# Layer tail split in halves across ScalarE and VectorE, with a new PSUM layout, paced weight loads, reordered start-up work and clock-keeping matmuls

A Trainium2 kernel in raw Bass, reviewed for correctness before it was run.

## The reference

~~~python
import numpy as np
import jax
import jax.numpy as jnp
def _softmax(x, axis=-1):
    return jax.nn.softmax(x, axis=axis)
def _gelu(x):
    return jax.nn.gelu(x, approximate=True)
def _silu(x):
    return jax.nn.silu(x)
def _sigmoid(x):
    return jax.nn.sigmoid(x)
def _layernorm(x, axis=-1, eps=1e-05):
    m = jnp.mean(x, axis=axis, keepdims=True)
    v = jnp.var(x, axis=axis, keepdims=True)
    return (x - m) / jnp.sqrt(v + eps)
def _scatter_add(tgt, idx, src, axis=0):
    return tgt.at[idx].add(src)
def _segment_sum(src, seg, n):
    return jax.ops.segment_sum(src, seg, n)
kernel_name = 'mk_dlrm_tower_d1_rec_r8_9e8956'
def setup_inputs(seed: int=0):
    np.random.seed(seed)
    _w = jnp.asarray
    def _rec_inputs():
        import jax
        import jax.numpy as jnp
        _tk = jax.random.key(seed)
        dense_ctx = jax.random.normal(jax.random.fold_in(_tk, 190), (512, 16), jnp.float32)
        ids = jnp.stack([jax.random.randint(jax.random.fold_in(_tk, 200 + f), (512,), 0, v, jnp.int32) for f, v in enumerate([1000, 1000, 125000, 1250, 1000, 12500, 1250, 1250, 1000, 12500, 1000, 1250, 1250, 1250, 1000, 1000, 1000, 1000, 12500, 12500, 1000, 1250, 1250, 1250, 12500, 12500, 1000])], axis=1)
        tbl_0 = 0.05 * jax.random.normal(jax.random.fold_in(_tk, 500 + 0), (1000, 128), jnp.float32)
        tbl_1 = 0.05 * jax.random.normal(jax.random.fold_in(_tk, 500 + 1), (1000, 128), jnp.float32)
        tbl_2 = 0.05 * jax.random.normal(jax.random.fold_in(_tk, 500 + 2), (125000, 128), jnp.float32)
        tbl_3 = 0.05 * jax.random.normal(jax.random.fold_in(_tk, 500 + 3), (1250, 128), jnp.float32)
        tbl_4 = 0.05 * jax.random.normal(jax.random.fold_in(_tk, 500 + 4), (1000, 128), jnp.float32)
        tbl_5 = 0.05 * jax.random.normal(jax.random.fold_in(_tk, 500 + 5), (12500, 128), jnp.float32)
        tbl_6 = 0.05 * jax.random.normal(jax.random.fold_in(_tk, 500 + 6), (1250, 128), jnp.float32)
        tbl_7 = 0.05 * jax.random.normal(jax.random.fold_in(_tk, 500 + 7), (1250, 128), jnp.float32)
        tbl_8 = 0.05 * jax.random.normal(jax.random.fold_in(_tk, 500 + 8), (1000, 128), jnp.float32)
        tbl_9 = 0.05 * jax.random.normal(jax.random.fold_in(_tk, 500 + 9), (12500, 128), jnp.float32)
        tbl_10 = 0.05 * jax.random.normal(jax.random.fold_in(_tk, 500 + 10), (1000, 128), jnp.float32)
        tbl_11 = 0.05 * jax.random.normal(jax.random.fold_in(_tk, 500 + 11), (1250, 128), jnp.float32)
        tbl_12 = 0.05 * jax.random.normal(jax.random.fold_in(_tk, 500 + 12), (1250, 128), jnp.float32)
        tbl_13 = 0.05 * jax.random.normal(jax.random.fold_in(_tk, 500 + 13), (1250, 128), jnp.float32)
        tbl_14 = 0.05 * jax.random.normal(jax.random.fold_in(_tk, 500 + 14), (1000, 128), jnp.float32)
        tbl_15 = 0.05 * jax.random.normal(jax.random.fold_in(_tk, 500 + 15), (1000, 128), jnp.float32)
        tbl_16 = 0.05 * jax.random.normal(jax.random.fold_in(_tk, 500 + 16), (1000, 128), jnp.float32)
        tbl_17 = 0.05 * jax.random.normal(jax.random.fold_in(_tk, 500 + 17), (1000, 128), jnp.float32)
        tbl_18 = 0.05 * jax.random.normal(jax.random.fold_in(_tk, 500 + 18), (12500, 128), jnp.float32)
        tbl_19 = 0.05 * jax.random.normal(jax.random.fold_in(_tk, 500 + 19), (12500, 128), jnp.float32)
        tbl_20 = 0.05 * jax.random.normal(jax.random.fold_in(_tk, 500 + 20), (1000, 128), jnp.float32)
        tbl_21 = 0.05 * jax.random.normal(jax.random.fold_in(_tk, 500 + 21), (1250, 128), jnp.float32)
        tbl_22 = 0.05 * jax.random.normal(jax.random.fold_in(_tk, 500 + 22), (1250, 128), jnp.float32)
        tbl_23 = 0.05 * jax.random.normal(jax.random.fold_in(_tk, 500 + 23), (1250, 128), jnp.float32)
        tbl_24 = 0.05 * jax.random.normal(jax.random.fold_in(_tk, 500 + 24), (12500, 128), jnp.float32)
        tbl_25 = 0.05 * jax.random.normal(jax.random.fold_in(_tk, 500 + 25), (12500, 128), jnp.float32)
        tbl_26 = 0.05 * jax.random.normal(jax.random.fold_in(_tk, 500 + 26), (1000, 128), jnp.float32)
        _rk = jax.random.fold_in(_tk, 7)
        W_top1 = 0.0161733 * jax.random.normal(jax.random.fold_in(_tk, 801), (3823, 512), jnp.float32)
        W_top2 = 0.0441942 * jax.random.normal(jax.random.fold_in(_tk, 802), (512, 256), jnp.float32)
        W_top3 = 0.0625 * jax.random.normal(jax.random.fold_in(_tk, 803), (256, 1), jnp.float32)
        b_top1 = jnp.zeros((512,), jnp.float32)
        b_top2 = jnp.zeros((256,), jnp.float32)
        return (dense_ctx, ids, tbl_0, tbl_1, tbl_2, tbl_3, tbl_4, tbl_5, tbl_6, tbl_7, tbl_8, tbl_9, tbl_10, tbl_11, tbl_12, tbl_13, tbl_14, tbl_15, tbl_16, tbl_17, tbl_18, tbl_19, tbl_20, tbl_21, tbl_22, tbl_23, tbl_24, tbl_25, tbl_26, W_top1, b_top1, W_top2, b_top2, W_top3)
    dense_ctx, ids, tbl_0, tbl_1, tbl_2, tbl_3, tbl_4, tbl_5, tbl_6, tbl_7, tbl_8, tbl_9, tbl_10, tbl_11, tbl_12, tbl_13, tbl_14, tbl_15, tbl_16, tbl_17, tbl_18, tbl_19, tbl_20, tbl_21, tbl_22, tbl_23, tbl_24, tbl_25, tbl_26, W_top1, b_top1, W_top2, b_top2, W_top3 = _rec_inputs()
    def _L0_rec_setup():
        import jax, jax.numpy as jnp
        import numpy as np
        NUM_FEATURES = 27
        FEATURE_DIM = 128
        BATCH = 2048
        _TRIU_I, _TRIU_J = np.triu_indices(NUM_FEATURES, k=1)
        key = jax.random.key(seed)
        embeddings = jax.random.normal(key, (BATCH, NUM_FEATURES, FEATURE_DIM), dtype=jnp.float32)
        return {'embeddings': embeddings}
    _L0_rec_all = _L0_rec_setup()
    _L0_rec_in = {k: v for k, v in _L0_rec_all.items() if k in ()}
    del _L0_rec_all
    return {'dense_ctx': dense_ctx, 'ids': ids, 'tbl_0': tbl_0, 'tbl_1': tbl_1, 'tbl_2': tbl_2, 'tbl_3': tbl_3, 'tbl_4': tbl_4, 'tbl_5': tbl_5, 'tbl_6': tbl_6, 'tbl_7': tbl_7, 'tbl_8': tbl_8, 'tbl_9': tbl_9, 'tbl_10': tbl_10, 'tbl_11': tbl_11, 'tbl_12': tbl_12, 'tbl_13': tbl_13, 'tbl_14': tbl_14, 'tbl_15': tbl_15, 'tbl_16': tbl_16, 'tbl_17': tbl_17, 'tbl_18': tbl_18, 'tbl_19': tbl_19, 'tbl_20': tbl_20, 'tbl_21': tbl_21, 'tbl_22': tbl_22, 'tbl_23': tbl_23, 'tbl_24': tbl_24, 'tbl_25': tbl_25, 'tbl_26': tbl_26, 'W_top1': W_top1, 'b_top1': b_top1, 'W_top2': W_top2, 'b_top2': b_top2, 'W_top3': W_top3}
def reference(dense_ctx, ids, tbl_0, tbl_1, tbl_2, tbl_3, tbl_4, tbl_5, tbl_6, tbl_7, tbl_8, tbl_9, tbl_10, tbl_11, tbl_12, tbl_13, tbl_14, tbl_15, tbl_16, tbl_17, tbl_18, tbl_19, tbl_20, tbl_21, tbl_22, tbl_23, tbl_24, tbl_25, tbl_26, W_top1, b_top1, W_top2, b_top2, W_top3):
    import jax
    import jax.numpy as jnp
    def _L0_rec_ref(embeddings):
        import jax, jax.numpy as jnp
        import numpy as np
        NUM_FEATURES = 27
        FEATURE_DIM = 128
        BATCH = 2048
        _TRIU_I, _TRIU_J = np.triu_indices(NUM_FEATURES, k=1)
        B = embeddings.shape[0]
        interactions = jnp.einsum('bfd,bgd->bfg', embeddings, embeddings)
        flat_interactions = interactions[:, _TRIU_I, _TRIU_J]
        flat_embeddings = embeddings.reshape(B, -1)
        return jnp.concatenate([flat_embeddings, flat_interactions], axis=1)
    e = jnp.stack([tbl_0[ids[:, 0]], tbl_1[ids[:, 1]], tbl_2[ids[:, 2]], tbl_3[ids[:, 3]], tbl_4[ids[:, 4]], tbl_5[ids[:, 5]], tbl_6[ids[:, 6]], tbl_7[ids[:, 7]], tbl_8[ids[:, 8]], tbl_9[ids[:, 9]], tbl_10[ids[:, 10]], tbl_11[ids[:, 11]], tbl_12[ids[:, 12]], tbl_13[ids[:, 13]], tbl_14[ids[:, 14]], tbl_15[ids[:, 15]], tbl_16[ids[:, 16]], tbl_17[ids[:, 17]], tbl_18[ids[:, 18]], tbl_19[ids[:, 19]], tbl_20[ids[:, 20]], tbl_21[ids[:, 21]], tbl_22[ids[:, 22]], tbl_23[ids[:, 23]], tbl_24[ids[:, 24]], tbl_25[ids[:, 25]], tbl_26[ids[:, 26]]], axis=1)
    z = _L0_rec_ref(e)
    z = z.reshape(z.shape[0], -1)
    h = jnp.concatenate([z, dense_ctx], axis=1)
    h = jnp.maximum(h @ W_top1 + b_top1, 0.0)
    h = jnp.maximum(h @ W_top2 + b_top2, 0.0)
    y = h @ W_top3
    return y
_drawn_inputs = setup_inputs
def setup_inputs(seed=0):
    import zlib
    import numpy as np
    out = dict(_drawn_inputs(seed))
    spreads = {'b_top1': (0.0, 0.1), 'b_top2': (0.0, 0.1)}
    factors = {}
    for name, (base, spread) in spreads.items():
        noise = np.random.default_rng([zlib.crc32(name.encode()), seed]).standard_normal(out[name].shape)
        drawn = base * np.exp(spread * noise) if base else spread * noise
        out[name] = jnp.asarray(drawn.astype(out[name].dtype))
    for name, factor in factors.items():
        out[name] = (out[name] * factor).astype(out[name].dtype)
    return out
~~~

## The kernel before

This version passed the check below.

~~~python
import concourse.bass as bass
from concourse import mybir
from contextlib import ExitStack
def dlrm_tower(nc, dense_ctx, ids, tables, W_top1, b_top1, W_top2, b_top2, W_top3, y_out):
    f32, f32r, i32 = mybir.dt.float32, mybir.dt.float32r, mybir.dt.int32
    ALU = mybir.AluOpType
    ACT = mybir.ActivationFunctionType
    P = 128
    B, F = ids.shape
    D = tables[0].shape[1]
    CTX = dense_ctx.shape[1]
    H1, H2 = W_top2.shape
    NT = B // P
    QF = 4
    NQ = -(-F // QF)
    RING = 14
    SPG = 4
    ROWS = P // SPG
    FM = F + F % 2
    NG = P // SPG
    GP = 8
    PG = NG // GP
    GSTEP = 256
    CI = -(-(F + 1) // 4)
    CTX_AT = 3 * ROWS
    STAGE = 10
    PER_DMA = 2
    PAIR0 = F * D
    CTX0 = PAIR0 + F * (F - 1) // 2
    HC = H1 // P
    MC = H2 // P
    assert B == NT * P and D == P and CTX < ROWS and H1 == 512 and F == 4 * CI - 1 and F <= ROWS
    def pair_row(f):
        return PAIR0 + f * (F - 1) - f * (f - 1) // 2
    def place(f):
        return divmod(f, CI)
    def quad_features(q):
        return range(QF * q, min(QF * q + QF, F))
    ctx = ExitStack()
    with ctx:
        def sb(name, shape, dt):
            return ctx.enter_context(nc.sbuf_tensor(name, shape, dt))
        def sem(name):
            return ctx.enter_context(nc.semaphore(name))
        w_hi = sb("w_hi", [P, F, H1], f32r)
        w_lo = sb("w_lo", [P, F, H1], f32r)
        w_pairs = sb("w_pairs", [P, CI, H1], f32)
        e = sb("e", [P, 2, 2, P, ROWS], f32r)
        x = sb("x", [P, CI, P], f32)
        rows = sb("rows", [P, RING, D], f32)
        stage = sb("stage", [P, STAGE, H1], f32)
        h1 = stage[:, 0, :]
        h1T = stage[:, 0, :].rearrange("p (c b) -> p c b", c=HC)
        h2T = stage[:, 0, 0:MC * P].rearrange("p (m b) -> p m b", m=MC)
        y_row = stage[0:1, 0, MC * P:MC * P + P]
        w2 = stage[:, 1:3, :].rearrange("p a (c n) -> p (a c) n", n=H2)
        y = stage[:, 3:10, :].rearrange("p a n -> p (a n)").rearrange("p (g m) -> p g m", m=SPG * FM)
        ids_sb = sb("ids_sb", [P, NT, F], i32)
        ctx_sb = sb("ctx_sb", [P, NT, CTX], f32)
        b2 = sb("b2", [P, MC], f32)
        w3 = sb("w3", [P, MC], f32)
        ident = sb("ident", [P, P], f32)
        h1_ps = [ctx.enter_context(nc.psum_tensor(f"h1_ps{i}", [P, H1], f32)) for i in range(2)]
        tp_ps = [ctx.enter_context(nc.psum_tensor(f"tp_ps{i}", [P, QF, P], f32)) for i in range(2)]
        gram_ps = ctx.enter_context(nc.psum_tensor("gram_ps", [P, 4 * 512], f32))
        h1T_ps = gram_ps[:, 0:HC * P]
        h2_ps = gram_ps[:, 512:512 + MC * P].rearrange("p (m b) -> p m b", m=MC)
        y_ps = gram_ps[0:1, 1024:1024 + P]
        ids0_loaded = sem("ids0_loaded")
        ids_loaded = sem("ids_loaded")
        ctx_loaded = sem("ctx_loaded")
        ident_zeroed = sem("ident_zeroed")
        ident_ready = sem("ident_ready")
        pads_ready = sem("pads_ready")
        rows_landed = [sem(f"rows_landed{i}") for i in range(RING)]
        w_landed = [sem(f"w_landed{i}") for i in range(STAGE // PER_DMA)]
        pairs_zeroed = sem("pairs_zeroed")
        pairs_loaded = sem("pairs_loaded")
        w_hi_ready = sem("w_hi_ready")
        w_lo_ready = sem("w_lo_ready")
        small_loaded = sem("small_loaded")
        transposed = sem("transposed")
        e_hi_ready = sem("e_hi_ready")
        e_lo_ready = sem("e_lo_ready")
        gram_done = sem("gram_done")
        half_a_ready = sem("half_a_ready")
        y_sum_ready = sem("y_sum_ready")
        x_act_ready = sem("x_act_ready")
        x_dve_ready = sem("x_dve_ready")
        h1_done = sem("h1_done")
        h1_ready = sem("h1_ready")
        h1_transposed = sem("h1_transposed")
        h1T_ready = sem("h1T_ready")
        h2_done = sem("h2_done")
        h2_ready = sem("h2_ready")
        y_done = sem("y_done")
        y_ready = sem("y_ready")
        y_stored = sem("y_stored")
        def tile_e(part, t, f0, f1):
            return e[:, t % 2, part, :, f0:f1].rearrange("p b f -> p f b")
        def w_sem(c):
            return w_landed[c % STAGE // PER_DMA]
        def w_count(c):
            return 16 * (c // STAGE + 1)
        def gram_view(part, b):
            banks = gram_ps[:, part % 2 * PG * GSTEP:(part % 2 + 1) * PG * GSTEP]
            return banks.rearrange("p (g m) -> p g m", m=GSTEP)[:, :, b * SPG * FM:(b + 1) * SPG * FM]
        def moves(classes):
            for s in classes:
                for q in range(4):
                    n = min(CI, F - CI * q)
                    to = x[ROWS * q:ROWS * q + F, 0:n, :].rearrange("p c (g s) -> p c g s", s=SPG)
                    at = s * FM + CI * q
                    yield to[:, :, :, s], y[ROWS * s:ROWS * s + F, :, at:at + n].rearrange("p g c -> p c g")
        def pair_weight_loads():
            for f in range(F - 1):
                q, c = place(f)
                yield w_pairs[ROWS * q + f + 1:ROWS * q + F, c, :], W_top1[pair_row(f):pair_row(f) + F - 1 - f, :]
            for q in range(4):
                f = 0
                while f < min(CI * (q + 1), F) - 1:
                    g0, g1 = max(CI * q, f + 1), min(CI * (q + 1), F)
                    c = place(g0)[1]
                    at = pair_row(f) + g0 - f - 1
                    if f + 1 < g0 and f + 2 < CI * q + 1:
                        step = pair_row(f + 1) - pair_row(f) - 1
                        src = W_top1[at:at + 2 * step, :].rearrange("(a c) n -> a c n", a=2)[:, 0:g1 - g0, :]
                        yield w_pairs[ROWS * q + f:ROWS * q + f + 2, c:c + g1 - g0, :], src
                        f += 2
                    else:
                        src = W_top1[at:at + g1 - g0, :].rearrange("(a c) n -> a c n", a=1)
                        yield w_pairs[ROWS * q + f:ROWS * q + f + 1, c:c + g1 - g0, :], src
                        f += 1
            yield w_pairs[CTX_AT:CTX_AT + CTX, CI - 1, :], W_top1[CTX0:CTX0 + CTX, :]
            yield w_pairs[CTX_AT + CTX:CTX_AT + CTX + 1, CI - 1, :], b_top1.rearrange("(a n) -> a n", a=1)
        GRAM_BEFORE_QUAD = {1: (0, 1, 2, 3), 2: (4, 5), 3: (6, 7)}
        N_PAIR_LOADS = len(list(pair_weight_loads()))
        block = ctx.enter_context(nc.Block())
        @block.sync
        def _(sp):
            ids_v = ids.rearrange("(t p) f -> p t f", p=P)
            sp.dma_start(ids_sb[:, 0, :], ids_v[:, 0, :]).then_inc(ids0_loaded, 16)
            pair_loads = list(pair_weight_loads())
            n_pair_loads = len(pair_loads)
            for c in range(0, F, PER_DMA):
                n = min(PER_DMA, F - c)
                if c >= STAGE:
                    sp.wait_ge(w_lo_ready, c + n - STAGE)
                sp.dma_start(stage[:, c % STAGE:c % STAGE + n, :],
                             W_top1[c * D:(c + n) * D, :].rearrange("(c p) n -> p c n", p=P)).then_inc(w_sem(c), 16)
                if c == 0:
                    sp.dma_start(ids_sb[:, 1:NT, :], ids_v[:, 1:NT, :]).then_inc(ids_loaded, 16)
                    sp.dma_start(ctx_sb[:, :, :], dense_ctx.rearrange("(t p) f -> p t f", p=P)).then_inc(ctx_loaded, 16)
                if c >= STAGE - PER_DMA:
                    if c == STAGE - PER_DMA:
                        sp.wait_ge(pairs_zeroed, 1)
                    for _ in range(3):
                        dst, src = pair_loads.pop(0)
                        sp.dma_start(dst, src).then_inc(pairs_loaded, 16)
            for dst, src in pair_loads:
                sp.dma_start(dst, src).then_inc(pairs_loaded, 16)
            assert n_pair_loads == N_PAIR_LOADS
            sp.wait_ge(w_lo_ready, F)
            sp.dma_start(w2, W_top2.rearrange("(c p) n -> p c n", p=P)).then_inc(small_loaded, 16)
            with nc.allow_non_contiguous_dma(reason="256 values"):
                sp.dma_start(b2[:, :], b_top2.rearrange("(m p) -> p m", p=P)).then_inc(small_loaded, 16)
                sp.dma_start(w3[:, :], W_top3.rearrange("(m p) o -> p (m o)", p=P)).then_inc(small_loaded, 16)
            for t in range(NT):
                sp.wait_ge(y_ready, t + 1)
                sp.dma_start(y_out[t * P:(t + 1) * P, :].rearrange("p o -> o p"), y_row).then_inc(y_stored, 16)
            sp.wait_ge(y_stored, 16 * NT)
        @block.gpsimd
        def _(pool):
            nc.gpsimd.memset(ident[:, :], 0.0).then_inc(ident_zeroed, 1)
            pool.wait_ge(ident_zeroed, 1)
            nc.gpsimd.affine_select(out=ident[:, :], in_=ident[:, :], compare_op=ALU.not_equal, fill=1.0,
                                    base=0, pattern=[[-1, P]], channel_multiplier=1).then_inc(ident_ready, 1)
            for k in range(NT * NQ):
                t, q = divmod(k, NQ)
                if k == 0:
                    pool.wait_ge(ids0_loaded, 16)
                if k == NQ:
                    pool.wait_ge(ids_loaded, 16)
                for f in quad_features(q):
                    n = t * F + f
                    if n >= RING:
                        old_t, old_f = divmod(n - RING, F)
                        pool.wait_ge(transposed, old_t * NQ + old_f // QF + 1)
                    nc.gpsimd.indirect_dma_start(
                        rows[:, n % RING, :], None, tables[f],
                        bass.IndirectOffsetOnAxis(ids_sb[:, t, f:f + 1], 0)).then_inc(rows_landed[n % RING], 16)
        @block.scalar
        def _(act):
            def split_w(c):
                act.wait_ge(w_sem(c), w_count(c))
                nc.scalar.activation(w_hi[:, c, :], stage[:, c % STAGE, :], ACT.Copy).then_inc(w_hi_ready, 1)
            def split_e(t, q):
                k = t * NQ + q
                fs = quad_features(q)
                if t == 0:
                    for c in fs:
                        split_w(c)
                if q == 0 and t >= 2:
                    act.wait_ge(gram_done, GP * (t - 1))
                act.wait_ge(transposed, k + 1)
                last = nc.scalar.activation(tile_e(0, t, fs[0], fs[-1] + 1), tp_ps[k % 2][:, 0:len(fs), :], ACT.Copy)
                if q == NQ - 1:
                    if t == 0:
                        act.wait_ge(pads_ready, 6)
                    else:
                        act.wait_ge(h1_done, t)
                    last = nc.scalar.activation(x[CTX_AT:CTX_AT + CTX, CI - 1, :],
                                                tp_ps[k % 2][0:CTX, QF - 1, :], ACT.Copy)
                last.then_inc(e_hi_ready, 1)
            def half_a(t, part):
                act.wait_ge(gram_done, GP * t + part + 1)
                if part == 0 and t == 0:
                    act.wait_ge(w_lo_ready, F)
                if part == 0 and t >= 1:
                    act.wait_ge(x_dve_ready, t)
                nc.scalar.activation(y[:, part * PG:(part + 1) * PG, :], gram_view(part, 0), ACT.Copy,
                                     scale=0.5).then_inc(half_a_ready, 1)
            def move_x(t):
                act.wait_ge(y_sum_ready, GP * (t + 1))
                if t >= 1:
                    act.wait_ge(h1_done, t)
                for dst, src in moves(range(0, SPG // 2)):
                    last = nc.scalar.activation(dst, src, ACT.Copy)
                last.then_inc(x_act_ready, 1)
            def relu_h1(t):
                act.wait_ge(h1_done, t + 1)
                if t == 0:
                    act.wait_ge(w_lo_ready, F)
                else:
                    act.wait_ge(y_stored, 16 * t)
                nc.scalar.activation(h1, h1_ps[t % 2][:, :], ACT.Relu).then_inc(h1_ready, 1)
            def relu_h2(t):
                act.wait_ge(h2_done, t + 1)
                if t == 0:
                    act.wait_ge(small_loaded, 48)
                for m in range(MC):
                    last = nc.scalar.activation(h2T[:, m, :], h2_ps[:, m, :], ACT.Relu, bias=b2[:, m:m + 1])
                last.then_inc(h2_ready, 1)
            split_e(0, 0)
            for t in range(NT + 1):
                for q in range(1, 4):
                    for part in GRAM_BEFORE_QUAD[q]:
                        if t >= 1:
                            half_a(t - 1, part)
                    if q == 3 and t >= 1:
                        move_x(t - 1)
                    if t < NT:
                        split_e(t, q)
                if t < NT:
                    split_e(t, 4)
                if t >= 1:
                    relu_h1(t - 1)
                if t < NT:
                    split_e(t, 5)
                    split_e(t, 6)
                if t >= 1:
                    relu_h2(t - 1)
                if t + 1 < NT:
                    split_e(t + 1, 0)
        @block.vector
        def _(dve):
            def split_w(c):
                dve.wait_ge(w_hi_ready, c + 1)
                nc.vector.tensor_tensor(w_lo[:, c, :], stage[:, c % STAGE, :], w_hi[:, c, :],
                                        ALU.subtract).then_inc(w_lo_ready, 1)
            def split_e(t, q):
                k = t * NQ + q
                fs = quad_features(q)
                if t == 0:
                    for c in fs:
                        split_w(c)
                dve.wait_ge(e_hi_ready, k + 1)
                nc.vector.tensor_tensor(tile_e(1, t, fs[0], fs[-1] + 1), tp_ps[k % 2][:, 0:len(fs), :],
                                        tile_e(0, t, fs[0], fs[-1] + 1), ALU.subtract).then_inc(e_lo_ready, 1)
            def add_b(t, part):
                dve.wait_ge(half_a_ready, GP * t + part + 1)
                sums = y[:, part * PG:(part + 1) * PG, :]
                nc.vector.tensor_tensor(sums, sums, gram_view(part, 1), ALU.add).then_inc(y_sum_ready, 1)
            def move_x(t):
                dve.wait_ge(y_sum_ready, GP * (t + 1))
                if t >= 1:
                    dve.wait_ge(h1_done, t)
                for dst, src in moves(range(SPG // 2, SPG)):
                    last = nc.vector.tensor_copy(dst, src)
                last.then_inc(x_dve_ready, 1)
            def copy_h1T(t):
                dve.wait_ge(h1_transposed, t + 1)
                nc.vector.tensor_copy(h1T, h1T_ps.rearrange("p (c b) -> p c b", c=HC)).then_inc(h1T_ready, 1)
            def copy_y(t):
                dve.wait_ge(y_done, t + 1)
                nc.vector.tensor_copy(y_row, y_ps).then_inc(y_ready, 1)
            def zero_unused():
                nc.vector.memset(w_pairs[:, :, :], 0.0).then_inc(pairs_zeroed, 1)
                for i in range(2):
                    for part in range(2):
                        nc.vector.memset(e[:, i, part, :, F:ROWS].bitcast(f32), 0.0).then_inc(pads_ready, 1)
                nc.vector.memset(x[:, :, :], 0.0).then_inc(pads_ready, 1)
                dve.wait_ge(pads_ready, 5)
                nc.vector.memset(x[CTX_AT:P, CI - 1, :], 1.0).then_inc(pads_ready, 1)
            split_e(0, 0)
            zero_unused()
            for t in range(NT + 1):
                for q in range(1, 4):
                    for part in GRAM_BEFORE_QUAD[q]:
                        if t >= 1:
                            add_b(t - 1, part)
                    if q == 3 and t >= 1:
                        move_x(t - 1)
                    if t < NT:
                        split_e(t, q)
                if t < NT:
                    split_e(t, 4)
                if t < NT:
                    split_e(t, 5)
                if t >= 1:
                    copy_h1T(t - 1)
                if t < NT:
                    split_e(t, 6)
                if t >= 1:
                    copy_y(t - 1)
                if t + 1 < NT:
                    split_e(t + 1, 0)
        @block.tensor
        def _(pe):
            def transposes(t, q):
                k = t * NQ + q
                if k == 0:
                    pe.wait_ge(ident_ready, 1)
                if k >= 2:
                    pe.wait_ge(e_lo_ready, k - 1)
                for i, f in enumerate(quad_features(q)):
                    n = t * F + f
                    pe.wait_ge(rows_landed[n % RING], 16 * (n // RING + 1))
                    last = nc.tensor.transpose(tp_ps[k % 2][:, i, :], rows[:, n % RING, :], ident[:, :])
                if q == NQ - 1:
                    if t == 0:
                        pe.wait_ge(ctx_loaded, 16)
                    last = nc.tensor.transpose(tp_ps[k % 2][0:CTX, QF - 1, :], ctx_sb[:, t, :], ident[:, :])
                last.then_inc(transposed, 1)
            def embeddings_h1(t, q, first=0, end=QF):
                if q == 0 and first == 0 and t >= 2:
                    pe.wait_ge(h1_ready, t - 1)
                pe.wait_ge(e_lo_ready, t * NQ + q + 1)
                for f in quad_features(q)[first:end]:
                    if t == 0:
                        pe.wait_ge(w_lo_ready, f + 1)
                    out, hi, lo = h1_ps[t % 2][:, :], e[:, t % 2, 0, :, f], e[:, t % 2, 1, :, f]
                    nc.tensor.matmul(out, hi, w_hi[:, f, :], start=f == 0, stop=False)
                    nc.tensor.matmul(out, hi, w_lo[:, f, :], start=False, stop=False)
                    nc.tensor.matmul(out, lo, w_hi[:, f, :], start=False, stop=False)
            def gram(t, part):
                if part == 0:
                    pe.wait_ge(e_lo_ready, (t + 1) * NQ)
                    if t == 0:
                        pe.wait_ge(pads_ready, 6)
                    else:
                        pe.wait_ge(y_ready, t)
                if part >= 2:
                    pe.wait_ge(y_sum_ready, GP * t + part - 1)
                for g in range(PG):
                    b = SPG * (part * PG + g)
                    at = (part % 2 * PG + g) * GSTEP
                    pair = e[:, t % 2, :, b:b + SPG, :]
                    last = nc.tensor.matmul(gram_ps[:, at:at + 2 * SPG * FM],
                                            pair[:, 0, :, :].rearrange("p s f -> p (s f)"),
                                            pair[:, :, :, 0:FM], start=True, stop=True)
                last.then_inc(gram_done, 1)
            def pairs_h1(t):
                pe.wait_ge(x_act_ready, t + 1)
                pe.wait_ge(x_dve_ready, t + 1)
                if t == 0:
                    pe.wait_ge(pairs_loaded, 16 * N_PAIR_LOADS)
                for c in range(CI):
                    last = nc.tensor.matmul(h1_ps[t % 2][:, :], x[:, c, :], w_pairs[:, c, :],
                                            start=False, stop=c == CI - 1)
                last.then_inc(h1_done, 1)
            def transpose_h1(t):
                pe.wait_ge(h1_ready, t + 1)
                for c in range(HC):
                    last = nc.tensor.transpose(h1T_ps[:, c * P:(c + 1) * P], h1[:, c * P:(c + 1) * P], ident[:, :])
                last.then_inc(h1_transposed, 1)
            def layer2(t):
                pe.wait_ge(h1T_ready, t + 1)
                if t == 0:
                    pe.wait_ge(small_loaded, 48)
                for m in range(MC):
                    for c in range(HC):
                        last = nc.tensor.matmul(h2_ps[:, m, :], w2[:, c, m * P:(m + 1) * P], h1T[:, c, :],
                                                start=c == 0, stop=c == HC - 1)
                last.then_inc(h2_done, 1)
            def layer3(t):
                pe.wait_ge(h2_ready, t + 1)
                for m in range(MC):
                    last = nc.tensor.matmul(y_ps, w3[:, m:m + 1], h2T[:, m, :], start=m == 0, stop=m == MC - 1)
                last.then_inc(y_done, 1)
            transposes(0, 0)
            for t in range(NT + 1):
                if t >= 1:
                    gram(t - 1, 0)
                    gram(t - 1, 1)
                    embeddings_h1(t - 1, 6, 0, 1)
                    gram(t - 1, 2)
                    embeddings_h1(t - 1, 6, 1, 2)
                    gram(t - 1, 3)
                    embeddings_h1(t - 1, 6, 2)
                if t < NT:
                    transposes(t, 1)
                if t >= 1:
                    gram(t - 1, 4)
                if t < NT:
                    embeddings_h1(t, 0, 0, 2)
                if t >= 1:
                    gram(t - 1, 5)
                if t < NT:
                    embeddings_h1(t, 0, 2)
                    transposes(t, 2)
                if t >= 1:
                    gram(t - 1, 6)
                if t < NT:
                    embeddings_h1(t, 1, 0, 2)
                if t >= 1:
                    gram(t - 1, 7)
                if t < NT:
                    embeddings_h1(t, 1, 2)
                    transposes(t, 3)
                    embeddings_h1(t, 2)
                    transposes(t, 4)
                    embeddings_h1(t, 3)
                if t >= 1:
                    pairs_h1(t - 1)
                if t < NT:
                    transposes(t, 5)
                    embeddings_h1(t, 4)
                if t >= 1:
                    transpose_h1(t - 1)
                if t < NT:
                    transposes(t, 6)
                    embeddings_h1(t, 5, 0, 2)
                if t >= 1:
                    layer2(t - 1)
                if t < NT:
                    embeddings_h1(t, 5, 2)
                if t >= 1:
                    layer3(t - 1)
                if t + 1 < NT:
                    transposes(t + 1, 0)
_TABLES = [f"tbl_{f}" for f in range(27)]
_INS = ["dense_ctx", "ids"] + _TABLES + ["W_top1", "b_top1", "W_top2", "b_top2", "W_top3"]
def kernel(**inputs):
    import numpy as _np
    import concourse.bacc as _bacc
    from concourse import mybir as _mybir
    from concourse.bass_utils import run_bass_kernel_spmd as _run
    nc = _bacc.Bacc("TRN2", target_bir_lowering=False, num_devices=1, dynamic_dma_scratch_size=4096)
    arrays, aps = {}, {}
    for name in _INS:
        a = _np.ascontiguousarray(inputs[name])
        arrays[f"in_{name}"] = a
        aps[name] = nc.dram_tensor(f"in_{name}", a.shape, _mybir.dt.from_np(a.dtype), kind="ExternalInput").ap()
    y = nc.dram_tensor("out_y", (aps["ids"].shape[0], 1), _mybir.dt.from_np(_np.dtype("float32")),
                       kind="ExternalOutput").ap()
    dlrm_tower(nc, aps["dense_ctx"], aps["ids"], [aps[n] for n in _TABLES], aps["W_top1"], aps["b_top1"],
               aps["W_top2"], aps["b_top2"], aps["W_top3"], y)
    return _run(nc, [arrays], core_ids=[0]).results[0]["out_y"]
~~~

## The change

The change shortens the serial tail of each batch tile. The layer-1 relu, the transposes of `h1`, the copies back to `h1T` and the layer-2 relu are each cut in two, so that ScalarE, VectorE and TensorE can overlap, and every half of the last three gets its own PSUM bank. The next tile's first gram part no longer waits for the previous tile's output. At the start, later weight loads yield to the first gathered rows and VectorE clears `w_pairs` earlier. Twelve matmuls with an unused result keep the TensorE clock up before the last tile's pair product.

~~~diff
--- before.py
+++ after.py
@@ -21,8 +21,9 @@
     GP = 8
     PG = NG // GP
     GSTEP = 256
     CI = -(-(F + 1) // 4)
+    WARM = 12
     CTX_AT = 3 * ROWS
     STAGE = 10
     PER_DMA = 2
     PAIR0 = F * D
@@ -62,11 +63,11 @@
         ident = sb("ident", [P, P], f32)
         h1_ps = [ctx.enter_context(nc.psum_tensor(f"h1_ps{i}", [P, H1], f32)) for i in range(2)]
         tp_ps = [ctx.enter_context(nc.psum_tensor(f"tp_ps{i}", [P, QF, P], f32)) for i in range(2)]
         gram_ps = ctx.enter_context(nc.psum_tensor("gram_ps", [P, 4 * 512], f32))
-        h1T_ps = gram_ps[:, 0:HC * P]
-        h2_ps = gram_ps[:, 512:512 + MC * P].rearrange("p (m b) -> p m b", m=MC)
-        y_ps = gram_ps[0:1, 1024:1024 + P]
+        h1T_ps = gram_ps[:, 0:1024].rearrange("p (h n) -> p h n", h=2)[:, :, 0:HC // 2 * P]
+        h2_ps = gram_ps[:, 1024:2048].rearrange("p (m n) -> p m n", m=MC)[:, :, 0:P]
+        y_ps = gram_ps[0:1, 1024 + P:1024 + 2 * P]
         ids0_loaded = sem("ids0_loaded")
         ids_loaded = sem("ids_loaded")
         ctx_loaded = sem("ctx_loaded")
         ident_zeroed = sem("ident_zeroed")
@@ -89,11 +90,13 @@
         x_dve_ready = sem("x_dve_ready")
         h1_done = sem("h1_done")
         h1_ready = sem("h1_ready")
         h1_transposed = sem("h1_transposed")
-        h1T_ready = sem("h1T_ready")
+        h1T_dve_ready = sem("h1T_dve_ready")
+        h1T_act_ready = sem("h1T_act_ready")
         h2_done = sem("h2_done")
-        h2_ready = sem("h2_ready")
+        h2_act_ready = sem("h2_act_ready")
+        h2_dve_ready = sem("h2_dve_ready")
         y_done = sem("y_done")
         y_ready = sem("y_ready")
         y_stored = sem("y_stored")
         def tile_e(part, t, f0, f1):
@@ -145,8 +148,10 @@
             for c in range(0, F, PER_DMA):
                 n = min(PER_DMA, F - c)
                 if c >= STAGE:
                     sp.wait_ge(w_lo_ready, c + n - STAGE)
+                elif c >= 4:
+                    sp.wait_ge(rows_landed[c - 4], 16)
                 sp.dma_start(stage[:, c % STAGE:c % STAGE + n, :],
                              W_top1[c * D:(c + n) * D, :].rearrange("(c p) n -> p c n", p=P)).then_inc(w_sem(c), 16)
                 if c == 0:
                     sp.dma_start(ids_sb[:, 1:NT, :], ids_v[:, 1:NT, :]).then_inc(ids_loaded, 16)
@@ -232,16 +237,20 @@
                 if t == 0:
                     act.wait_ge(w_lo_ready, F)
                 else:
                     act.wait_ge(y_stored, 16 * t)
-                nc.scalar.activation(h1, h1_ps[t % 2][:, :], ACT.Relu).then_inc(h1_ready, 1)
+                for half in range(2):
+                    cols = slice(half * H1 // 2, (half + 1) * H1 // 2)
+                    nc.scalar.activation(h1[:, cols], h1_ps[t % 2][:, cols], ACT.Relu).then_inc(h1_ready, 1)
+            def copy_h1T(t):
+                act.wait_ge(h1_transposed, 2 * t + 2)
+                nc.scalar.activation(h1T[:, HC // 2:HC, :].rearrange("p c b -> p (c b)"), h1T_ps[:, 1, :],
+                                     ACT.Copy).then_inc(h1T_act_ready, 1)
             def relu_h2(t):
                 act.wait_ge(h2_done, t + 1)
                 if t == 0:
                     act.wait_ge(small_loaded, 48)
-                for m in range(MC):
-                    last = nc.scalar.activation(h2T[:, m, :], h2_ps[:, m, :], ACT.Relu, bias=b2[:, m:m + 1])
-                last.then_inc(h2_ready, 1)
+                nc.scalar.activation(h2T[:, 0, :], h2_ps[:, 0, :], ACT.Relu, bias=b2[:, 0:1]).then_inc(h2_act_ready, 1)
             split_e(0, 0)
             for t in range(NT + 1):
                 for q in range(1, 4):
                     for part in GRAM_BEFORE_QUAD[q]:
@@ -256,8 +265,11 @@
                 if t >= 1:
                     relu_h1(t - 1)
                 if t < NT:
                     split_e(t, 5)
+                if t >= 1:
+                    copy_h1T(t - 1)
+                if t < NT:
                     split_e(t, 6)
                 if t >= 1:
                     relu_h2(t - 1)
                 if t + 1 < NT:
@@ -270,9 +282,9 @@
                                         ALU.subtract).then_inc(w_lo_ready, 1)
             def split_e(t, q):
                 k = t * NQ + q
                 fs = quad_features(q)
-                if t == 0:
+                if t == 0 and q >= 1:
                     for c in fs:
                         split_w(c)
                 dve.wait_ge(e_hi_ready, k + 1)
                 nc.vector.tensor_tensor(tile_e(1, t, fs[0], fs[-1] + 1), tp_ps[k % 2][:, 0:len(fs), :],
@@ -288,23 +300,32 @@
                 for dst, src in moves(range(SPG // 2, SPG)):
                     last = nc.vector.tensor_copy(dst, src)
                 last.then_inc(x_dve_ready, 1)
             def copy_h1T(t):
-                dve.wait_ge(h1_transposed, t + 1)
-                nc.vector.tensor_copy(h1T, h1T_ps.rearrange("p (c b) -> p c b", c=HC)).then_inc(h1T_ready, 1)
+                dve.wait_ge(h1_transposed, 2 * t + 1)
+                nc.vector.tensor_copy(h1T[:, 0:HC // 2, :].rearrange("p c b -> p (c b)"),
+                                      h1T_ps[:, 0, :]).then_inc(h1T_dve_ready, 1)
+            def relu_h2(t):
+                dve.wait_ge(h2_done, t + 1)
+                if t == 0:
+                    dve.wait_ge(small_loaded, 48)
+                nc.vector.tensor_scalar(h2T[:, 1, :], h2_ps[:, 1, :], b2[:, 1:2], 0.0,
+                                        ALU.add, ALU.max).then_inc(h2_dve_ready, 1)
             def copy_y(t):
                 dve.wait_ge(y_done, t + 1)
                 nc.vector.tensor_copy(y_row, y_ps).then_inc(y_ready, 1)
             def zero_unused():
-                nc.vector.memset(w_pairs[:, :, :], 0.0).then_inc(pairs_zeroed, 1)
                 for i in range(2):
                     for part in range(2):
                         nc.vector.memset(e[:, i, part, :, F:ROWS].bitcast(f32), 0.0).then_inc(pads_ready, 1)
                 nc.vector.memset(x[:, :, :], 0.0).then_inc(pads_ready, 1)
                 dve.wait_ge(pads_ready, 5)
                 nc.vector.memset(x[CTX_AT:P, CI - 1, :], 1.0).then_inc(pads_ready, 1)
+            nc.vector.memset(w_pairs[:, :, :], 0.0).then_inc(pairs_zeroed, 1)
+            for c in quad_features(0):
+                split_w(c)
+            zero_unused()
             split_e(0, 0)
-            zero_unused()
             for t in range(NT + 1):
                 for q in range(1, 4):
                     for part in GRAM_BEFORE_QUAD[q]:
                         if t >= 1:
@@ -321,8 +342,9 @@
                     copy_h1T(t - 1)
                 if t < NT:
                     split_e(t, 6)
                 if t >= 1:
+                    relu_h2(t - 1)
                     copy_y(t - 1)
                 if t + 1 < NT:
                     split_e(t + 1, 0)
         @block.tensor
@@ -343,9 +365,9 @@
                     last = nc.tensor.transpose(tp_ps[k % 2][0:CTX, QF - 1, :], ctx_sb[:, t, :], ident[:, :])
                 last.then_inc(transposed, 1)
             def embeddings_h1(t, q, first=0, end=QF):
                 if q == 0 and first == 0 and t >= 2:
-                    pe.wait_ge(h1_ready, t - 1)
+                    pe.wait_ge(h1_ready, 2 * (t - 1))
                 pe.wait_ge(e_lo_ready, t * NQ + q + 1)
                 for f in quad_features(q)[first:end]:
                     if t == 0:
                         pe.wait_ge(w_lo_ready, f + 1)
@@ -357,10 +379,10 @@
                 if part == 0:
                     pe.wait_ge(e_lo_ready, (t + 1) * NQ)
                     if t == 0:
                         pe.wait_ge(pads_ready, 6)
-                    else:
-                        pe.wait_ge(y_ready, t)
+                if part == 1 and t >= 1:
+                    pe.wait_ge(y_ready, t)
                 if part >= 2:
                     pe.wait_ge(y_sum_ready, GP * t + part - 1)
                 for g in range(PG):
                     b = SPG * (part * PG + g)
@@ -379,36 +401,46 @@
                     last = nc.tensor.matmul(h1_ps[t % 2][:, :], x[:, c, :], w_pairs[:, c, :],
                                             start=False, stop=c == CI - 1)
                 last.then_inc(h1_done, 1)
             def transpose_h1(t):
-                pe.wait_ge(h1_ready, t + 1)
-                for c in range(HC):
-                    last = nc.tensor.transpose(h1T_ps[:, c * P:(c + 1) * P], h1[:, c * P:(c + 1) * P], ident[:, :])
-                last.then_inc(h1_transposed, 1)
+                for half in range(2):
+                    pe.wait_ge(h1_ready, 2 * t + half + 1)
+                    for i in range(HC // 2):
+                        c = half * HC // 2 + i
+                        last = nc.tensor.transpose(h1T_ps[:, half, i * P:(i + 1) * P], h1[:, c * P:(c + 1) * P],
+                                                   ident[:, :])
+                    last.then_inc(h1_transposed, 1)
             def layer2(t):
-                pe.wait_ge(h1T_ready, t + 1)
                 if t == 0:
                     pe.wait_ge(small_loaded, 48)
-                for m in range(MC):
-                    for c in range(HC):
+                for c in range(HC):
+                    if c == 0:
+                        pe.wait_ge(h1T_dve_ready, t + 1)
+                    if c == HC // 2:
+                        pe.wait_ge(h1T_act_ready, t + 1)
+                    for m in range(MC):
                         last = nc.tensor.matmul(h2_ps[:, m, :], w2[:, c, m * P:(m + 1) * P], h1T[:, c, :],
                                                 start=c == 0, stop=c == HC - 1)
                 last.then_inc(h2_done, 1)
             def layer3(t):
-                pe.wait_ge(h2_ready, t + 1)
+                pe.wait_ge(h2_act_ready, t + 1)
+                pe.wait_ge(h2_dve_ready, t + 1)
                 for m in range(MC):
                     last = nc.tensor.matmul(y_ps, w3[:, m:m + 1], h2T[:, m, :], start=m == 0, stop=m == MC - 1)
                 last.then_inc(y_done, 1)
+            def keep_clock():
+                for _ in range(WARM):
+                    nc.tensor.matmul(tp_ps[0][:, :, :].rearrange("p i b -> p (i b)"), w_hi[:, 0, 0:P], w_lo[:, 0, :],
+                                     start=True, stop=True)
             transposes(0, 0)
             for t in range(NT + 1):
                 if t >= 1:
                     gram(t - 1, 0)
                     gram(t - 1, 1)
-                    embeddings_h1(t - 1, 6, 0, 1)
+                    embeddings_h1(t - 1, 6, 0, 2)
                     gram(t - 1, 2)
-                    embeddings_h1(t - 1, 6, 1, 2)
+                    embeddings_h1(t - 1, 6, 2)
                     gram(t - 1, 3)
-                    embeddings_h1(t - 1, 6, 2)
                 if t < NT:
                     transposes(t, 1)
                 if t >= 1:
                     gram(t - 1, 4)
@@ -430,8 +462,10 @@
                     transposes(t, 3)
                     embeddings_h1(t, 2)
                     transposes(t, 4)
                     embeddings_h1(t, 3)
+                if t == NT:
+                    keep_clock()
                 if t >= 1:
                     pairs_h1(t - 1)
                 if t < NT:
                     transposes(t, 5)
~~~

## The check

The check is the build for the chip, then a run in the instruction-level simulator with its race detector on. The run must end, and the outputs must be finite and agree with the reference within bounds. The ways it can end:

A. it passes
B. a data race: two accesses to the same memory (SBUF, PSUM or DRAM) that nothing orders, a PSUM bank conflict among them
C. a semaphore race: a wait that different increments can meet, or an increment or clear that is not ordered with a wait and can change what the wait sees
D. deadlock or hang: instructions wait on each other for ever, whether the build finds the cycle, the simulator stops, or the run times out
E. NaN or inf turns up in an output or on the way
F. wrong values: finite, but they differ from the reference by more than the check allows
G. a read of memory that was never written or still holds another tile's data, or an access out of bounds
H. the build refuses the kernel: no space, an operand or instruction that the hardware rules do not allow, or a check of the builder such as low-precision accumulation
I. the chip stops the program with an error

## The review, before the run

**PSUM layout.** `gram_ps` covers four banks. `h1T_ps` half 0 lies in bank 0 and half 1 in bank 1. `h2_ps` m=0 lies in bank 2 and m=1 in bank 3. `y_ps` is columns 1152–1279, the second 128 columns of bank 2.
- While VectorE reads half 0, TensorE writes half 1 in another bank. ScalarE reads bank 1 only after `h1_transposed >= 2t+2`.
- `layer2` may start on c=0,1 while ScalarE still reads bank 1. It writes only banks 2 and 3.
- The two relus of layer 2 read banks 2 and 3 separately.
- `layer3` writes bank 2 only after both `h2_act_ready` and `h2_dve_ready`.

**Accumulation bits.** `layer2` now runs c outside m, so two groups are open at once. The Trainium skill's PSUM page says a starting matmul clears the bits of its whole bank in the quadrants it writes. The two groups are in different banks, so neither start disturbs the other. The start of `y_ps` clears bank 2 when `h2_ps` has already been consumed.

**Moved `y_ready` wait.** `gram(t, 0)` writes banks 0 and 1. Their last readers are the two `h1T` copies, and TensorE waited for both inside `layer2(t-1)`. `gram(t, 1)` writes banks 2 and 3 after `pe.wait_ge(y_ready, t)`, which follows `copy_y(t-1)`. All odd parts come later.

**Aliases in `stage[:, 0, :]`.** `h1`, `h1T`, `h2T` and `y_row` share 512 columns.
- VectorE writes columns 0–255 after the half-0 transposes; TensorE then still reads only 256–511.
- ScalarE overwrites 256–511 after the second count.
- `h2T` (0–255) is written after `h2_done`, when every read of `h1T` has ended.
- `y_row` (256–383) is guarded by `y_stored` before the next `relu_h1`.

**Counts.** `h1_ready` and `h1_transposed` rise by 2 per tile. Waits are 2t+1 and 2t+2, and the reuse wait `2 * (t - 1)` is 2 at t=2 and 4 at t=3, matching `relu_h1(t-2)`. The four split semaphores rise once per tile. `pads_ready` still reaches 6, `pairs_zeroed` 1 and `w_lo_ready` 27: four splits come before the loop and `q >= 1` avoids repeating them.

**Deadlock.** In the middle of a tile ScalarE runs `relu_h1`, `split_e(t,5)`, `copy_h1T`, `split_e(t,6)`, `relu_h2`. TensorE issues `transposes(t,5)` and `transpose_h1` before `transposes(t,6)`, then `layer2`, then `layer3`. VectorE follows the same order. Each wait points to work already issued earlier in the other queues. `embeddings_h1(t-1, 6)` is sliced 0–2 and 2–4 over three features, so none is lost. It still precedes gram part 7, which guards the reuse of `e`.

**Start-up.** SP waits on `rows_landed[0]`, `[2]`, `[4]` at c=4, 6, 8. GpSimd issues those gathers after `ids0_loaded` alone, so there is no cycle. VectorE's early splits need only weight loads c=0 and c=2, which are not gated. The pad memsets touch columns 27–31 of `e`, disjoint from ScalarE's features.

**Least trusted place.** SP is a second waiter on `rows_landed`, and the slot's next gather (n=14, 16, 18) does not wait for SP. However, n=14 requires `transposed >= 1`, and TensorE signals that only after `rows_landed[0] >= 16`. The first 16 can therefore only come from n=0; slots 2 and 4 follow the same chain. The full count of 16 is what the skill's DMA page requires for landed data. A later rise that is ordered after the counted 16 cannot invalidate a `>=` wait, and SP does not use the row data.

**`keep_clock`.** It writes `tp_ps[0]` at t=NT. The last use of that bank is k=26, and TensorE has already waited for `e_lo_ready >= 28`. Operands are f32r [128,128] and [128,512], both written; the output is exactly one bank and nobody reads it.

**Numerics and operands.** `tensor_scalar` with add then max and an SBUF pointer scalar equals relu(x + b). `b2` is covered by VectorE's own `small_loaded` wait. It takes one PSUM tensor input. All reshaped views are contiguous with equal element counts.

Chances: A 91%, B 3%, C 2%, D 1%, E 0.5%, F 1%, G 0.5%, H 1%, I 0%.

Forecast: A.

## The result

The version passed the check.

## Why

The version passed, and the version before it passed too. No run with a part left out is shown, so the account below rests on the code. Every slip named is not run.

**Halves in separate banks.** `h1T_ps` half 0 lies in bank 0 and half 1 in bank 1. VectorE starts at `dve.wait_ge(h1_transposed, 2 * t + 1)`, while TensorE may still write half 1. In the old one-bank layout that read and that write could have met in one bank. The two layer-2 relus are alike: `h2_ps` m=0 is in bank 2 and m=1 in bank 3, so ScalarE and VectorE read different banks.

**Two open groups in `layer2`.** The loops now run c outside m, so both m groups are open together. A starting matmul clears the written-bits of its whole bank in the quadrants it writes. With both groups in one bank, the start of m=1 would have cleared m=0's bits, and the c=1 product would have replaced the c=0 product. Separate banks keep both sums.

**The moved `y_ready` wait.** `gram(t, 0)` writes banks 0 and 1. TensorE has already passed `h1T_dve_ready` and `h1T_act_ready` in `layer2(t - 1)`, so their readers are done. `gram(t, 1)` writes banks 2 and 3, and `y_ps` is in bank 2. Its wait is needed: the `e_lo_ready` count that part 0 waits for is raised by `split_e(t, 6)`, which VectorE runs before `copy_y(t - 1)`. Without `pe.wait_ge(y_ready, t)`, the gram write and that copy could meet in bank 2.

**The shared columns of `stage[:, 0, :]`.** VectorE writes columns 0–255 only after the half-0 transposes, and ScalarE writes 256–511 only after both. `h2T` is written after `h2_done`, when `layer2` has read all of `h1T`. The next `relu_h1` waits for `y_stored`.

**Doubled counts.** `h1_ready` and `h1_transposed` rise twice per tile, and the waits use 2t+1 and 2t+2. The reuse wait `2 * (t - 1)` is correct, but TensorE has already seen that count in `transpose_h1(t - 2)` one trip earlier. A stale `t - 1` there would probably have done no harm.

**Start-up.** `if t == 0 and q >= 1` keeps the first four splits from running twice. Without it `w_lo_ready` would run four ahead: SP could refill a stage slot that VectorE was still reading. TensorE's `w_lo_ready` waits would no longer show that the feature they name had been split, though `embeddings_h1` also waits for `e_lo_ready`, which VectorE raises after the quad's splits. SP's waits on `rows_landed[0]`, `[2]` and `[4]` depend on gathers that need only `ids0_loaded`, which SP's first load raises. The second gather into slot 0 waits for `transposed >= 1`, which itself follows the first 16 on that semaphore. Slots 2 and 4 follow the same rule.

**`keep_clock`.** It writes `tp_ps[0]`, last used at k=26, after TensorE has waited for `e_lo_ready >= 28`. The open group of the last tile is in `h1_ps[1]`, another bank. Aimed at that bank, it would have overwritten the running sum, since its output fills the bank.

The evidence does not settle whether any of this is faster, nor how wide the margin to the bounds is.

## On a chip

The Trainium skill's page on TensorE says that the array's clock follows its recent activity, so it takes a profiled or timed run on a chip to show whether the twelve matmuls of `keep_clock` hold it up; a pass in the simulator says nothing of that. How the f32r products round on a chip compared with the simulator is not shown by anything above.

## The review in hindsight

The forecast was right. The deciding step was to map every view of `gram_ps` to its bank and then test the new loop order and the moved wait against that map. This closed the bank conflicts, the two open groups in `layer2` and the early `gram(t, 0)` together.

The place it trusted least, SP as a second waiter on `rows_landed`, was closed by following the slot's next gather back to `transposed >= 1`. That rules out a wait met by different increments.

Two steps stayed short. It matched `2 * (t - 1)` to `relu_h1(t-2)` without noticing that `transpose_h1` had already waited for that count. For `keep_clock` it checked the earlier readers of `tp_ps[0]`, but did not say that the still open group in `h1_ps[1]` lies in another bank. Neither changes the result.

## What to carry to other kernels

When a stage is split between two engines, write down the PSUM bank of each half before looking at the semaphores: halves that one engine writes or reads while another engine touches its neighbour need different banks, or at least different quadrants of one bank. When loops are exchanged so that several accumulation groups are open together, check that no start falls in a bank and quadrant where another group is still running. When a wait is moved later, list what the unguarded work writes and find the earlier wait on the same engine that already covers its last reader.
